# Four-slot staging for the Q/K split parts in the projection phase, with its batch loops unrolled and its semaphore counts rebased

A Trainium2 kernel in raw Bass, reviewed for correctness before it was run.

## The reference

~~~python
import numpy as np
import jax
import jax.numpy as jnp
def _softmax(x, axis=-1):
    return jax.nn.softmax(x, axis=axis)
def _gelu(x):
    return jax.nn.gelu(x, approximate=True)
def _silu(x):
    return jax.nn.silu(x)
def _sigmoid(x):
    return jax.nn.sigmoid(x)
def _layernorm(x, axis=-1, eps=1e-05):
    m = jnp.mean(x, axis=axis, keepdims=True)
    v = jnp.var(x, axis=axis, keepdims=True)
    return (x - m) / jnp.sqrt(v + eps)
def _scatter_add(tgt, idx, src, axis=0):
    return tgt.at[idx].add(src)
def _segment_sum(src, seg, n):
    return jax.ops.segment_sum(src, seg, n)
kernel_name = 'mk_seq_postln_d1_jaxref_r8_ee2948'
def setup_inputs(seed: int=0):
    np.random.seed(seed)
    _w = jnp.asarray
    def _L0_attn_setup():
        import jax, jax.numpy as jnp
        import numpy as np
        D_MODEL = 128
        N_HEADS = 16
        SEQ_LEN = 256
        BATCH = 4
        D_HEAD = D_MODEL // N_HEADS
        key = jax.random.key(seed)
        ks = jax.random.split(key, 5)
        s = 1.0 / np.sqrt(D_MODEL)
        x = jax.random.normal(ks[0], (BATCH, SEQ_LEN, D_MODEL), dtype=jnp.float32)
        W_qkv = jax.random.uniform(ks[1], (3 * D_MODEL, D_MODEL), jnp.float32, -s, s)
        b_qkv = jax.random.uniform(ks[2], (3 * D_MODEL,), jnp.float32, -s, s)
        W_o = jax.random.uniform(ks[3], (D_MODEL, D_MODEL), jnp.float32, -s, s)
        b_o = jax.random.uniform(ks[4], (D_MODEL,), jnp.float32, -s, s)
        return {'x': x, 'W_qkv': W_qkv, 'b_qkv': b_qkv, 'W_o': W_o, 'b_o': b_o}
    _L0_attn_in = _L0_attn_setup()
    def _L0_ffn_setup():
        import jax, jax.numpy as jnp
        import numpy as np
        B, T, D = (2, 256, 128)
        DCD = 512
        RET = 128
        NEXP = 512
        NKEYS = 64
        H = 4
        KPH = 8
        key = jax.random.key(seed)
        ks = jax.random.split(key, 10)
        s = lambda k, shape, scale: jax.random.normal(k, shape, jnp.float32) * scale
        return {'hidden_states': jax.random.normal(ks[0], (B, T, D), jnp.float32), 'Wg': s(ks[1], (D, DCD), 0.02), 'bg': jnp.zeros((DCD,), jnp.float32), 'Wu': s(ks[2], (D, DCD), 0.02), 'bu': jnp.zeros((DCD,), jnp.float32), 'Wd': s(ks[3], (DCD, D), 0.02), 'bd': jnp.zeros((D,), jnp.float32), 'Wq': s(ks[4], (D, RET * H), 0.02), 'keys': s(ks[5], (H, NKEYS, 2, RET // 2), 0.02), 'down_embed': s(ks[6], (NEXP, D), 0.02), 'up_embed': s(ks[7], (NEXP, D), 0.02)}
    _L0_ffn_in = _L0_ffn_setup()
    _d = {'L0_attn_x': _L0_attn_in['x'], 'L0_attn_W_qkv': _L0_attn_in['W_qkv'], 'L0_attn_b_qkv': _L0_attn_in['b_qkv'], 'L0_attn_W_o': _L0_attn_in['W_o'], 'L0_attn_b_o': _L0_attn_in['b_o'], 'L0_ffn_Wg': _L0_ffn_in['Wg'], 'L0_ffn_bg': _L0_ffn_in['bg'], 'L0_ffn_Wu': _L0_ffn_in['Wu'], 'L0_ffn_bu': _L0_ffn_in['bu'], 'L0_ffn_Wd': _L0_ffn_in['Wd'], 'L0_ffn_bd': _L0_ffn_in['bd'], 'L0_ffn_Wq': _L0_ffn_in['Wq'], 'L0_ffn_keys': _L0_ffn_in['keys'], 'L0_ffn_down_embed': _L0_ffn_in['down_embed'], 'L0_ffn_up_embed': _L0_ffn_in['up_embed']}
    _x0 = _d['L0_attn_x']
    _d['L0_attn_x'] = jax.random.normal(jax.random.fold_in(jax.random.key(seed), 1), (4, 1024, 128), dtype=_x0.dtype)
    del _x0
    return _d
def reference(L0_attn_x, L0_attn_W_qkv, L0_attn_b_qkv, L0_attn_W_o, L0_attn_b_o, L0_ffn_Wg, L0_ffn_bg, L0_ffn_Wu, L0_ffn_bu, L0_ffn_Wd, L0_ffn_bd, L0_ffn_Wq, L0_ffn_keys, L0_ffn_down_embed, L0_ffn_up_embed):
    def _L0_attn_ref(x, W_qkv, b_qkv, W_o, b_o):
        import jax, jax.numpy as jnp
        import numpy as np
        D_MODEL = 128
        N_HEADS = 16
        SEQ_LEN = 256
        BATCH = 4
        D_HEAD = D_MODEL // N_HEADS
        b, t, d = x.shape
        qkv = x @ W_qkv.T + b_qkv
        qkv = qkv.reshape(b, t, 3, N_HEADS, D_HEAD)
        Q, K, V = jnp.moveaxis(qkv, 2, 0)
        Q = Q.transpose(0, 2, 1, 3)
        K = K.transpose(0, 2, 1, 3)
        V = V.transpose(0, 2, 1, 3)
        scores = jnp.einsum('bhqd,bhkd->bhqk', Q, K) / np.sqrt(D_HEAD)
        causal = jnp.triu(jnp.full((t, t), -jnp.inf, dtype=scores.dtype), k=1)
        attn = jax.nn.softmax(scores + causal, axis=-1)
        O = jnp.einsum('bhqk,bhkd->bhqd', attn, V)
        O = O.transpose(0, 2, 1, 3).reshape(b, t, d)
        return O @ W_o.T + b_o
    def _L0_ffn_ref(hidden_states, Wg, bg, Wu, bu, Wd, bd, Wq, keys, down_embed, up_embed):
        import jax, jax.numpy as jnp
        import numpy as np
        B, T, D = (2, 256, 128)
        DCD = 512
        RET = 128
        NEXP = 512
        NKEYS = 64
        H = 4
        KPH = 8
        b, t, d = hidden_states.shape
        q = (hidden_states @ Wq).reshape(b, t, 2, H, RET // 2)
        sim = jnp.einsum('btphn,hkpn->pbthk', q, keys)
        sc, ix = jax.lax.top_k(sim, KPH)
        sx, sy = (sc[0], sc[1])
        ixx, ixy = (ix[0], ix[1])
        all_sc = (sx[..., :, None] + sy[..., None, :]).reshape(b, t, H, KPH * KPH)
        all_ix = (ixx[..., :, None] * NKEYS + ixy[..., None, :]).reshape(b, t, H, KPH * KPH)
        scores, pk = jax.lax.top_k(all_sc, KPH)
        idx = jnp.take_along_axis(all_ix, pk, axis=-1)
        de = down_embed[idx]
        ue = up_embed[idx]
        w = jnp.einsum('btd,bthkd->bthk', hidden_states, de)
        w = jax.nn.silu(w) * jax.nn.softmax(scores, axis=-1)
        experts_states = jnp.einsum('bthk,bthkd->btd', w, ue)
        mlp = jax.nn.silu(hidden_states @ Wg + bg) * (hidden_states @ Wu + bu) @ Wd + bd
        return mlp + experts_states
    x = L0_attn_x
    x = _layernorm(x + _L0_attn_ref(x, L0_attn_W_qkv, L0_attn_b_qkv, L0_attn_W_o, L0_attn_b_o), axis=-1)
    x = _layernorm(x + _L0_ffn_ref(x, L0_ffn_Wg, L0_ffn_bg, L0_ffn_Wu, L0_ffn_bu, L0_ffn_Wd, L0_ffn_bd, L0_ffn_Wq, L0_ffn_keys, L0_ffn_down_embed, L0_ffn_up_embed), axis=-1)
    return x
_drawn_inputs = setup_inputs
def setup_inputs(seed=0):
    import zlib
    import numpy as np
    out = dict(_drawn_inputs(seed))
    spreads = {'L0_ffn_bg': (0.0, 0.8), 'L0_ffn_bu': (0.0, 0.8), 'L0_ffn_bd': (0.0, 0.1)}
    factors = {'L0_ffn_Wg': 4.416,
     'L0_ffn_Wu': 4.35,
     'L0_ffn_Wd': 3.949,
     'L0_ffn_Wq': 8.0,
     'L0_ffn_keys': 8.0,
     'L0_ffn_down_embed': 7.049,
     'L0_ffn_up_embed': 7.42}
    for name, (base, spread) in spreads.items():
        noise = np.random.default_rng([zlib.crc32(name.encode()), seed]).standard_normal(out[name].shape)
        drawn = base * np.exp(spread * noise) if base else spread * noise
        out[name] = jnp.asarray(drawn.astype(out[name].dtype))
    for name, factor in factors.items():
        out[name] = (out[name] * factor).astype(out[name].dtype)
    return out
~~~

## The kernel before

This version passed the check below.

Parts that the change does not touch are left out, as marked.

~~~python
from contextlib import ExitStack
import concourse.bass as bass
from concourse import mybir
F32 = mybir.dt.float32
BF16 = mybir.dt.bfloat16
U32 = mybir.dt.uint32
ALU = mybir.AluOpType
ACT = mybir.ActivationFunctionType
AX = mybir.AxisListType
P = 128
BATCH, SEQ, D = 4, 1024, 128
HEADS, DH = 16, 8
TOKENS = BATCH * SEQ
TILES = TOKENS // P
CHUNK = 512
CHUNKS = TOKENS // CHUNK
TPC = CHUNK // P
HG = 4
GH = HEADS // HG
GROUPS = BATCH * HG
PARTS = 3
SPLIT_ROWS = PARTS * PARTS * DH
M_ROW = SPLIT_ROWS
VW = DH + 1
F = 512
FC = F // P
NEXP = 512
NK = 64
RH = 4
KPH = 8
XIN = NEXP // NK
EPS = 1e-5
SM_SCALE = float(DH) ** -0.5
BIG = 3.0e38
MARKED = 2.9e38
FAR = 1.0e38
UNITS = []
# ... lines 38 to 45 left out
NU = len(UNITS)
PIECES = [(_k, _a) for _k in range(NU) for _a in range(2)]
PPG = len(PIECES)
HALF_PIECES = sum(2 for _half, _at, _w in UNITS if _half == 0)
DIAG_UNITS = [k for k, (h, at, w) in enumerate(UNITS) if at[0][0] >= 4 * h]
SPG = NU * GH
MPG = len(DIAG_UNITS) * GH
MAXC = []
# ... lines 54 to 58 left out
CPG = len(MAXC)
AHEAD = 18
GROUP_ORDER = "xpxxpxsxxsxxsxxsxppxxsxsxxpxxxsspxxsxsxppxxsxxsxxxxxsspxsxxsxpxxsxsxpxssxxxpsxsxxsxs"
CARRIED = 4
COPY_AT = (12, 4)
X_SLOTS = 3
VG_AT = 41
FREE = 2
ONE = 1
S_BANK, O_BANK, X_BANK = 0, 4, 5
PV_START = 4
M_STEPS = 6
NCAND = 2 * KPH + 2 * (KPH - 2)
PE_ORDER = ("out3-1 hid1+1 sim3+1 sum+2 mix0 exp0+1 hid2+1 hid3+1 exp1+1 exp2+1 mix1 out0 out1 mix2 exp3+1 "
             "turn+2 mix3 sim0+2 out2 sim1+2 hid0+2 sim2+2").split()
ACT_ORDER = ("g0+1 cs2+1 sq-1 g1+1 e4 sp+2 e5 cs3+1 d0+1 g2+1 g3+1 d1+1 x0+1 e6 l0+1 e7 d2+1 d3+1 xt+2 e0+1 "
              "e1+1 cs0+2 x1+1 e2+1 l1+1 cs1+2 e3+1").split()
DVE_ORDER = ("w1-1 m6-1 nb0 m7-1 norm+1 w2-1 cand1 t1 w3-1 m0 m1 den1 m2 top0+1 m3 h0+1 nb1 h1+1 top1+1 m4 "
              "cand0+1 m5 top2+1 w0 h2+1 h3+1 fin-1 t0+1 top3+1 den0+1").split()
POOL_ORDER = ("s1 s2 add1-1 low0 rstd+1 add2-1 add3-1 low1 s3 weigh+2 s0+1 add0 pow-1").split()
FIRST_ROUND, LAST_ROUND = -2, CHUNKS
# ... lines 80 to 90 left out
RING_ITEMS = []
# ... lines 92 to 98 left out
RING_AT = {item: n for n, item in enumerate(RING_ITEMS)}
RING = 3
def by_act(n):
    return sum(item[0] != "up" for item in RING_ITEMS[:n + 1])
def by_dve(n):
    return sum(item[0] == "up" for item in RING_ITEMS[:n + 1])
def wait_alone(eng, signal, value, done):
    if not isinstance(value, int):
        value = eng.to_reg(value)
    eng.wait_ge(done, 1)
    eng.wait_ge(signal, value)
def build(nc, x, W_qkv, b_qkv, W_o, b_o, Wg, bg, Wu, bu, Wd, bd, Wq, keys, down, up, out):
    q_scr = nc.dram_tensor("q_scr", [GROUPS, GH, 5, DH, SEQ], BF16).ap()
    k_scr = nc.dram_tensor("k_scr", [GROUPS, GH, PARTS, DH, SEQ], BF16).ap()
    m_scr = nc.dram_tensor("m_scr", [GROUPS, P, PARTS * 32], BF16).ap()
    o_scr = nc.dram_tensor("o_scr", [GROUPS, P, SEQ], F32).ap()
    r_scr = nc.dram_tensor("r_scr", [BATCH, P, P], F32).ap()
    with ExitStack() as ctx:
        def sb(name, shape, dt=F32):
            return ctx.enter_context(nc.sbuf_tensor(name, shape, dt))
        def sem(name):
            return ctx.enter_context(nc.semaphore(name))
        ps = ctx.enter_context(nc.psum_tensor("ps", [P, 8, 512], F32))
# ... lines 122 to 149 left out
        v_ready = sem("v_ready")
        q_read = sem("q_read")
        v_read = sem("v_read")
        r_made = sem("r_made")
        p2_made = sem("p2_made")
        p3_made = sem("p3_made")
        qk_stored = [sem(f"qk_stored{u}") for u in range(2)]
        p3_stored = [sem(f"p3_stored{u}") for u in range(2)]
        pads_made = sem("pads_made")
        xop_loaded = [sem(f"xop_loaded{u}") for u in range(2)]
        sop_loaded = [sem(f"sop_loaded{u}") for u in range(2)]
        mrow_loaded = [sem(f"mrow_loaded{u}") for u in range(2)]
        mx_ready = sem("mx_ready")
        mx_read = sem("mx_read")
# ... lines 164 to 222 left out
        def load_att(eng, c):
            b, u = divmod(c, 2)
            rows = o_scr[b * HG:(b + 1) * HG].rearrange("g (h r) t -> (g h) r t", r=32)
            eng.dma_start(attO[:, u, :], rows[:, 0:DH, CHUNK * u:CHUNK * (u + 1)]).then_inc(att_loaded[u], 16)
            each = r_scr[b].rearrange("(h k) t -> h (k t)", k=SEQ // P)[:, CHUNK * u:CHUNK * (u + 1)]
            eng.dma_start(rcpB[:, u, :], each.unsqueeze(1).broadcast_to([HEADS, DH, CHUNK])).then_inc(att_loaded[u], 16)
        operands = ctx.enter_context(ExitStack())
        vaug = operands.enter_context(nc.sbuf_tensor("vaug", [P, GROUPS, SEQ // P, GH, VW], F32))
        qs = operands.enter_context(nc.sbuf_tensor("qs", [P, 2, 2, PARTS, CHUNK], BF16))
        Qx, Kx, Qa, Ka = [operands.enter_context(nc.sbuf_tensor(name, [P, 2, GH, SEQ], BF16))
                          for name in ("Qx", "Kx", "Qa", "Ka")]
        def q_part(b, u, s):
            return q_scr[bass.ds(b * HG, HG), :, s, :, CHUNK * u:CHUNK * (u + 1)].rearrange("n h d t -> (n h) d t")
        def k_part(b, u, s):
            return k_scr[bass.ds(b * HG, HG), :, s, :, CHUNK * u:CHUNK * (u + 1)].rearrange("n h d t -> (n h) d t")
        def load_parts(eng, qdst, kdst, g, done):
# ... lines 239 to 242 left out
                eng.dma_start(kdst[rows * r:rows * (r + 1), :, :],
                              k_scr[g].rearrange("n h s d t -> (n s d) h t")).then_inc(done, 16)
        STORES = 6
        def store_parts(sp, b):
            for u in range(2):
                sp.wait_ge(p2_made, 4 * b + 2 * u + 2)
                for s in (0, 1, 3, 4):
                    sp.dma_start(q_part(b, u, s), qs[:, u, 0, s % PARTS, :]).then_inc(qk_stored[u], 16)
                for s in (0, 1):
                    sp.dma_start(k_part(b, u, s), qs[:, u, 1, s, :]).then_inc(qk_stored[u], 16)
        with ExitStack() as phase:
            def sa(name, shape, dt=F32):
                return phase.enter_context(nc.sbuf_tensor(name, shape, dt))
            wqkv_nat = sa("wqkv_nat", [P, 3, P])
            wo_nat = sa("wo_nat", [P, P])
            down_nat = sa("down_nat", [P, FC, D])
# ... lines 259 to 263 left out
            xT = sa("xT", [P, 2, CHUNK])
            qf = sa("qf", [P, 2, 2, CHUNK])
            rf = sa("rf", [P, 2, 2, CHUNK])
            with nc.Block() as block:
                @block.sync
                def _(sp):
                    for signal in (*qk_stored, v_ready, p3_made, s_ready, *o_stored, o_read):
                        sp.sem_inc(signal, ONE)
                    sp.dma_start(down_nat[:], down.rearrange("(c p) d -> p c d", p=P)).then_inc(prep_loaded, 16)
                    sp.dma_start(wq_nat[:], Wq).then_inc(prep_loaded, 16)
                    sp.dma_start(wo_nat[:], W_o).then_inc(prep_loaded, 16)
                    sp.wait_ge(kbd_zeroed, 1)
                    for p in range(2):
# ... lines 277 to 283 left out
                    sp.dma_start(up_sb[:], up.rearrange("(c p) d -> p c d", p=P)).then_inc(wts_loaded, 16)
                    for i, bias in enumerate((bg, bu)):
                        sp.dma_start(bgu[:, i, :], bias.rearrange("(c p) -> p c", p=P),
                                     allow_slow_non_contiguous=True).then_inc(wts_loaded, 16)
                    sp.dma_start(bd_col[:], bd.rearrange("(p o) -> p o", o=1),
                                 allow_slow_non_contiguous=True).then_inc(wts_loaded, 16)
                    with sp.Fori(0, BATCH - 1) as b:
                        store_parts(sp, b)
                    for u in range(2):
                        sp.wait_ge(qk_stored[u], STORES * 16 + ONE)
                        sp.wait_ge(p3_stored[u], 32)
                    sp.wait_ge(pads_made, 2)
                    load_parts(sp, Qx[:, 0], Kx[:, 0], bass.ds(0, 1), xop_loaded[0])
                    sp.wait_ge(wts_loaded, 16 * 7)
                @block.gpsimd
                def _(pool):
# ... lines 300 to 303 left out
                    pool.memset(kbdT[:], 0.0).then_inc(kbd_zeroed, 1)
                    pool.memset(vaug[:], 1.0).then_inc(consts_made, 1)
                    pool.memset(mhalf[:], -0.5)
                    pool.wait_ge(consts_made, 2)
                    pool.tensor_scalar(center[:], ident[:], -1.0 / D, None, ALU.add).then_inc(consts_made, 1)
                    pool.memset(Kx[:], 0.0).then_inc(pads_made, 1)
                    def third_parts(b, store=True):
                        for u in range(2):
                            if not isinstance(b, int) or b > 0:
                                pool.wait_ge(p3_stored[u], 32 * b)
                            for w in range(2):
                                pool.wait_ge(p2_made, 4 * b + 2 * u + w + 1)
                                pool.tensor_tensor(qs[:, u, w, 2, :], rf[:, u, w, :], qs[:, u, w, 1, :],
                                                   ALU.subtract).then_inc(p3_made, 1)
                            if not store:
                                continue
                            pool.wait_ge(p3_made, 4 * b + 2 * u + 2 + ONE)
                            pool.dma_start(q_part(b, u, 2), qs[:, u, 0, 2, :]).then_inc(p3_stored[u], 16)
                            pool.dma_start(k_part(b, u, 2), qs[:, u, 1, 2, :]).then_inc(p3_stored[u], 16)
                    third_parts(0)
                    with pool.Fori(1, BATCH - 1) as b:
                        third_parts(b)
                    third_parts(BATCH - 1, store=False)
                @block.scalar
                def _(act):
                    act.dma_start(wqkv_nat[:], W_qkv.rearrange("(c p) d -> p c d", p=P)).then_inc(wqkv_loaded, 16)
                    bqkv = b_qkv.rearrange("(w p) -> p w", w=3)
                    act.dma_start(bqk[:], bqkv[:, 0:2], allow_slow_non_contiguous=True).then_inc(wqkv_loaded, 16)
                    act.dma_start(bo_col[:], b_o.rearrange("(p o) -> p o", o=1),
                                  allow_slow_non_contiguous=True).then_inc(wqkv_loaded, 16)
                    act.dma_start(bv_row[:], b_qkv.rearrange("(w d) -> w d", w=3)[2:3, :].broadcast_to([P, D])).then_inc(wqkv_loaded, 16)
                    for u in range(2):
                        act.dma_start(xin[:, u, :, :], x_chunks[u]).then_inc(x_loaded[u], 16)
                    def turned_weights(n, bank, dst):
                        act.wait_ge(wT_ready, n)
                        src = ps[:, bank, 0:dst.free_size()]
                        if len(dst.shape) == 3:
                            src = src.rearrange("p (a b) -> p a b", b=P)
                        act.activation(dst, src, ACT.Copy).then_inc(wT_read, 1)
                    turned_weights(1, 0, WqkvT[:, :, :])
                    act.wait_ge(wqkv_loaded, 64)
                    act.sem_inc(q_read, 2 * FREE)
                    def first_parts(b, more):
                        for u in range(2):
                            if more:
                                act.wait_ge(xT_ready, 2 * b + u + 1)
                                act.dma_start(xin[:, u, :, :], x_chunks[bass.ds(2 * b + u + 2, 1)].rearrange(
                                    "c p t d -> (c p) t d")).then_inc(x_loaded[u], 16)
                            act.wait_ge(xT_read, 2 * b + u + 1 + FREE)
                            act.activation(xbT[:, 2 * b + u, :] if isinstance(b, int) else
                                           xbT[:, bass.ds(2 * b + u, 1), :].rearrange("p c t -> p (c t)"),
                                           xT[:, u, :], ACT.Identity, bias=bo_col[:, 0:1]).then_inc(xb_made, 1)
                            act.wait_ge(qk_stored[u], STORES * 16 * b + ONE)
                            for w in range(2):
                                act.wait_ge(qk_ready, 4 * b + 2 * u + w + 1)
                                act.activation(qf[:, u, w, :], ps[:, 2 + 2 * w + u, :], ACT.Identity,
                                               bias=bqk[:, w:w + 1])
                                act.activation(qs[:, u, w, 0, :], ps[:, 2 + 2 * w + u, :], ACT.Identity,
                                               bias=bqk[:, w:w + 1]).then_inc(q_read, 1)
                    with act.Fori(0, BATCH - 1) as b:
                        first_parts(b, True)
                    first_parts(BATCH - 1, False)
                    for n, (bank, dst) in enumerate(((1, WoC[:, :]), (2, downT[:, :]), (3, WqT[:, :, :]),
                                                     (4, kbd[:, :, :]), (5, Wsim[:, :, :]))):
                        turned_weights(n + 2, bank, dst)
                @block.tensor
                def _(pe):
                    pe.wait_ge(consts_made, 2)
# ... lines 372 to 375 left out
                    pe.wait_ge(wT_read, 1)
                    def turn(b, u):
                        n = 2 * b + u
                        pe.wait_ge(x_loaded[u], 16 * b + 16)
                        pe.wait_ge(xT_read, n + 1)
                        for t in range(TPC):
                            mm = pe.transpose(ps[:, u, P * t:P * (t + 1)], xin[:, u, t, :], ident[:])
                        mm.then_inc(xT_ready, 1)
                    def project(b, u):
                        n = 2 * b + u
                        pe.wait_ge(xT_read, n + 1 + FREE)
                        for w in range(2):
                            pe.wait_ge(q_read, 2 * n + w + 1)
                            pe.matmul(ps[:, 2 + 2 * w + u, :], WqkvT[:, w, :], xT[:, u, :],
                                      start=True, stop=True).then_inc(qk_ready, 1)
                        pe.wait_ge(v_read, n + 1)
                        for t in range(TPC):
                            mm = pe.matmul(ps[:, 6 + u, P * t:P * (t + 1)], xT[:, u, P * t:P * (t + 1)],
                                           WqkvT[:, 2, :], start=True, stop=True)
                        mm.then_inc(v_ready, 1)
                    turn(0, 0)
                    with pe.Fori(0, BATCH - 1) as b:
                        turn(b, 1)
                        project(b, 0)
                        turn(b + 1, 0)
                        project(b, 1)
                    turn(BATCH - 1, 1)
                    project(BATCH - 1, 0)
                    project(BATCH - 1, 1)
                    pe.wait_ge(xT_read, 2 * BATCH + FREE)
                    pe.wait_ge(q_read, 4 * BATCH + 2 * FREE)
                    pe.wait_ge(prep_loaded, 16 * 11)
                    pe.wait_ge(consts_made, 4)
                    pe.matmul(ps[:, 1, 0:P], wo_nat[:], center[:], start=True, stop=True).then_inc(wT_ready, 1)
                    for bank, blocks in ((2, [down_nat[:, c, :] for c in range(4)]),
                                         (3, [wq_nat[:, P * c:P * (c + 1)] for c in range(4)]),
# ... lines 412 to 420 left out
                def _(dve):
                    dve.sem_inc(xT_read, FREE)
                    dve.sem_inc(v_read, FREE)
                    dve.memset(Qx[:], 0.0).then_inc(pads_made, 1)
                    dve.wait_ge(consts_made, 3)
                    dve.wait_ge(wqkv_loaded, 64)
                    def copy_turned(b, u):
                        n = 2 * b + u
                        dve.wait_ge(xT_ready, n + 1)
                        if not isinstance(b, int) or b > 0:
                            dve.wait_ge(v_ready, n - 1 + ONE)
                            dve.wait_ge(xb_made, n - 1)
                        dve.tensor_copy(xT[:, u, :], ps[:, u, :]).then_inc(xT_read, 1)
                    def split(b, u):
                        n = 2 * b + u
                        for w in range(2):
                            dve.wait_ge(q_read, 2 * n + w + 1 + 2 * FREE)
                            dve.wait_ge(p3_made, 4 * b + ONE)
                            dve.tensor_tensor(rf[:, u, w, :], qf[:, u, w, :], qs[:, u, w, 0, :],
                                              ALU.subtract).then_inc(r_made, 1)
                            dve.wait_ge(r_made, 2 * n + w + 1)
                            dve.tensor_copy(qs[:, u, w, 1, :], rf[:, u, w, :]).then_inc(p2_made, 1)
                        dve.wait_ge(v_ready, n + 1 + ONE)
                        for t in range(TPC):
                            dst = vaug[:, bass.ds(b * HG, HG), TPC * u + t, :, 0:DH]
                            last = dve.tensor_tensor(dst, ps[:, 6 + u, P * t:P * (t + 1)].rearrange(
                                "p (g h d) -> p g h d", g=HG, d=DH), bv_row[:].rearrange(
                                "p (g h d) -> p g h d", g=HG, d=DH), ALU.add)
                        last.then_inc(v_read, 1)
                    copy_turned(0, 0)
                    copy_turned(0, 1)
                    with dve.Fori(0, BATCH - 1) as b:
                        for u in range(2):
                            split(b, u)
                            copy_turned(b + 1, u)
                    split(BATCH - 1, 0)
                    split(BATCH - 1, 1)
        with ExitStack() as phase:
            def sa(name, shape, dt=F32):
                return phase.enter_context(nc.sbuf_tensor(name, shape, dt))
# ... lines 461 to 469 left out
            with nc.Block() as block:
                @block.sync
                def _(sp):
                    def m_rows(g, u, reg):
# ... lines 474 to 477 left out
                        for blk in range(4):
                            dst = Qa[M_ROW:M_ROW + PARTS, u, :, :].rearrange(
                                "s h (i b r) -> s b (h i) r", b=4, r=32)[:, blk]
                            sp.dma_start(dst, src[blk]).then_inc(mrow_loaded[u], 16)
                    load_parts(sp, Qx[:, 1], Kx[:, 1], bass.ds(1, 1), xop_loaded[1])
                    store_parts(sp, BATCH - 1)
                    for u in range(2):
                        sp.wait_ge(p3_made, 4 * (BATCH - 1) + 2 * u + 2 + ONE)
                        sp.dma_start(q_part(BATCH - 1, u, 2), qs[:, u, 0, 2, :]).then_inc(qk_stored[u], 16)
                        sp.dma_start(k_part(BATCH - 1, u, 2), qs[:, u, 1, 2, :]).then_inc(qk_stored[u], 16)
                    sp.wait_ge(pads_made, 5)
                    load_parts(sp, Qa[:, 0], Ka[:, 0], bass.ds(0, 1), sop_loaded[0])
                    for u in range(2):
                        sp.wait_ge(qk_stored[u], STORES * 16 * BATCH + 32 + ONE)
                        sp.wait_ge(p3_stored[u], 32 * (BATCH - 1))
                    m_rows(0, 0, bass.ds(0, 1))
                    def store_o(n, half):
                        sp.wait_ge(o_read, 2 * n + half + 1 + ONE)
                        sp.dma_start(o_scr[bass.ds(n, 1), :, CHUNK * half:CHUNK * (half + 1)].rearrange(
                            "n p t -> (n p) t"), Os[:, half, :]).then_inc(o_stored[half], 16)
                    def load_next_max(n, u):
                        sp.wait_ge(mx_read, CPG * (n - 1))
                        load_parts(sp, Qx[:, u], Kx[:, u], bass.ds(n, 1), xop_loaded[u])
                    def group(n, u, ahead):
                        sp.wait_ge(s_ready, SPG * n + ONE)
                        load_parts(sp, Qa[:, 1 - u], Ka[:, 1 - u], bass.ds(n + 1, 1), sop_loaded[1 - u])
                        store_o(n, 0)
# ... lines 505 to 515 left out
                    for half in range(2):
                        sp.wait_ge(o_stored[half], 16 * HG * (BATCH - 1) + ONE)
                    for b in range(BATCH - 1):
                        load_dens(sp, b)
# ... lines 520 to 528 left out
                def _(pool):
# ... lines 530 to 535 left out
                    def group(n):
                        for r, k in enumerate(DIAG_UNITS):
                            step = UNITS[k][1][1][3]
                            for hh in range(GH):
                                wait_alone(pool, exp_done, SPG * n + GH * k + hh + 1 + FREE, pads_made)
                                diag = probs[:, k % 2, hh, 0:2 * step].rearrange("p (a c) -> p a c", a=2)[:, :, 0:P]
                                pool.affine_select(out=diag, in_=diag, compare_op=ALU.is_ge, fill=0.0, base=0,
# ... lines 543 to 546 left out
                def _(act):
                    act.sem_inc(exp_done, FREE)
                    def copy_out(n, half):
                        act.wait_ge(pv_done, PPG * n + (HALF_PIECES if half == 0 else PPG) + PV_START)
                        act.wait_ge(o_stored[half], 16 * n + ONE)
                        act.activation(Os[:, half, :], ps[:, O_BANK, :], ACT.Copy).then_inc(o_read, 1)
                    def group(n):
                        for e in range(SPG):
# ... lines 555 to 560 left out
                            if hh == 0:
                                act.wait_ge(pv_done, PPG * n + 2 * (k - 1) + PV_START)
                            act.wait_ge(s_ready, SPG * n + e + 1 + ONE)
                            bank = S_BANK + 2 * (e % 2)
                            act.activation(probs[:, k % 2, hh, 0:width],
# ... lines 566 to 572 left out
                def _(pe):
                    pe.sem_inc(pv_done, PV_START)
                    def max_chunk(base, f, u, load):
                        i, part, hh, c0, c1 = MAXC[f]
                        if f == 0:
                            pe.wait_ge(xop_loaded[u], load)
                        if not (isinstance(base, int) and base + f < X_SLOTS):
                            pe.wait_ge(mx_read, base + f + 1 - X_SLOTS)
                        pe.matmul(ps[:, X_BANK + f % X_SLOTS, 0:c1 - c0], Qx[:, u, hh, P * i:P * (i + 1)],
                                  Kx[:, u, hh, c0:c1], start=True, stop=True).then_inc(mx_ready, 1)
                    def products(n, u, r):
                        k, place = PIECES[r]
                        half, tiles, width = UNITS[k]
                        if r == 0:
                            pe.wait_ge(o_read, 2 * n + ONE)
                            pe.wait_ge(v_staged, n + 3)
                        if r == HALF_PIECES:
                            pe.wait_ge(o_read, 2 * n + 1 + ONE)
                        if place == 0 and k in DIAG_UNITS:
                            pe.wait_ge(masked, MPG * n + GH * (DIAG_UNITS.index(k) + 1))
                        elif place == 0:
                            pe.wait_ge(exp_done, SPG * n + GH * (k + 1) + FREE)
                        j, q0, w, off = tiles[place]
                        for hh in range(GH):
                            mm = pe.matmul(ps[32 * hh:32 * hh + VW, O_BANK, q0 - CHUNK * half:q0 - CHUNK * half + w],
                                           Vg[:, u, j, hh, :], probs[:, k % 2, hh, off:off + w],
                                           start=(j == 0), stop=(j == 4 * half + 3), skip_group_check=True)
                        mm.then_inc(pv_done, 1)
                    def scores(n, u, e, load):
                        k, hh = divmod(e, GH)
                        if e == 0:
                            pe.wait_ge(sop_loaded[u], 6 * 16 * load)
                            pe.wait_ge(mrow_loaded[u], 4 * 16 * load)
                        pe.wait_ge(exp_done, SPG * n + e + 1)
                        for j, q0, w, off in UNITS[k][1]:
                            bank = S_BANK + 2 * (e % 2) + off // CHUNK
                            mm = pe.matmul(ps[:, bank, off % CHUNK:off % CHUNK + w], Ka[:, u, hh, P * j:P * (j + 1)],
                                           Qa[:, u, hh, q0:q0 + w], start=True, stop=True)
                        mm.then_inc(s_ready, 1)
                    for f in range(CPG):
                        max_chunk(0, f, 0, 6 * 16)
                    for f in range(AHEAD):
                        max_chunk(CPG, f, 1, 6 * 16)
                    def group(n, u, turn, last):
                        e = f = r = 0
                        for step in GROUP_ORDER:
                            if step == "s":
                                scores(n, u, e, turn + 1)
                                e += 1
# ... lines 622 to 625 left out
                                    products(n - 1, 1 - u, PPG - CARRIED + r)
                                r += 1
                            else:
                                if f + AHEAD < CPG and last < 2:
                                    max_chunk(CPG * (n + 1), f + AHEAD, 1 - u, 0)
                                elif f + AHEAD >= CPG and last < 1:
                                    max_chunk(CPG * (n + 2), f + AHEAD - CPG, u, 6 * 16 * (turn + 2))
                                f += 1
                    group(0, 0, 0, 0)
                    group(1, 1, 0, 0)
                    with pe.Fori(0, GROUPS // 2 - 2) as i:
                        for u in range(2):
                            group(2 * i + 2 + u, u, i + 1, 0)
# ... lines 639 to 643 left out
                def _(dve):
                    dve.memset(ps[:, O_BANK, :], 0.0).then_inc(v_staged, 1)
                    dve.memset(mx[:], -BIG).then_inc(v_staged, 1)
                    dve.tensor_copy(Vg[:, 0, :, :, :], vaug[:, 0, :, :, :]).then_inc(v_staged, 1)
                    dve.wait_ge(v_staged, 3)
                    dve.wait_ge(pads_made, 3)
                    def max_chunk(base, f):
                        i, part, hh, c0, c1 = MAXC[f]
                        w = c1 - c0
# ... lines 653 to 663 left out
                    def split_max(g):
                        c = M_STEPS * g
                        dve.wait_ge(mx_read, CPG * (g + 1))
                        dve.tensor_tensor(mm_[:].rearrange("p (h i) -> p h i", h=GH), mx[:, :, :, 0], mx[:, :, :, 1],
                                          ALU.max).then_inc(m_chain, 1)
# ... lines 669 to 704 left out
                    for i, w in enumerate((Wd_sb, up_sb)):
                        dve.wait_ge(wsum_made, i + 1)
                        dve.scalar_tensor_tensor(out=w[:], in0=wsum[:, i, :].unsqueeze(2).broadcast_to([P, FC, D]),
                                                 scalar=-1.0 / D, in1=w[:], op0=ALU.mult,
                                                 op1=ALU.add).then_inc(wsum_made, 1)
                    dve.wait_ge(dn_loaded, 16 * HG * (BATCH - 1))
                    dve.reciprocal(dn[:, 0:BATCH - 1, :], dn[:, 0:BATCH - 1, :]).then_inc(rcp_made, 1)
        operands.close()
        with ExitStack() as phase:
            def sa(name, shape, dt=F32):
                return phase.enter_context(nc.sbuf_tensor(name, shape, dt))
# ... lines 716 to 725 left out
            V = sa("V", [P, 2, TPC * RH, KPH])
            cand = sa("cand", [P, TPC * RH, NCAND])
            T = sa("T", [P, 2, TPC * RH, KPH])
# ... lines 729 to 732 left out
            S = sa("S", [P, TPC, RH, NEXP])
            A = sa("A", [P, TPC, RH, NEXP])
# ... lines 735 to 740 left out
            PRH = 2 * RH
            TURN, RING_BANK, AT, OUT, E_BANK = 0, 1, 4, 5, 6
            LAST = CHUNKS - 1
# ... lines 744 to 747 left out
            with nc.Block() as block:
                @block.sync
                def _(sp):
                    for half in range(2):
                        sp.wait_ge(o_stored[half], 16 * GROUPS + ONE)
                    load_dens(sp, BATCH - 1)
                    sp.wait_ge(rcp_made, 2)
# ... lines 755 to 815 left out
                def _(act):
                    act.activation(eps_col[:], mhalf[:, 0:1], ACT.Copy, bias=EPS, scale=0.0).then_inc(consts_made, 1)
                    def spread(c, bank, which, made, done, var):
                        act.wait_ge(made, c + 1 if which == 0 else TPC * (c + 1))
                        for t in range(TPC):
                            if t >= 2 or c > 0:
# ... lines 822 to 825 left out
                        act.activation(veps[:, which, c % 2, :], ss[:, which, c % 2, :], ACT.Identity,
                                       bias=eps_col[:, 0:1]).then_inc(var, 1)
                    def spread1(c):
                        spread(c, TURN, 0, y_ready, sq_done, var_ready)
                    def spread2(c):
                        spread(c, OUT, 1, out_ready, sq2_done, var2_ready)
                    def x1_turned(c):
# ... lines 833 to 838 left out
                        act.activation(x1bT[:, c % 3, :], ps[:, TURN, :], ACT.Identity,
                                       bias=bd_col[:, 0:1]).then_inc(x1T_copied, 1)
                    def copy_sim(c, t):
                        act.wait_ge(ring_ready, RING_AT["sim", c, t] + 1)
# ... lines 843 to 846 left out
                    def exps(c, g):
# ... lines 848 to 850 left out
                        for hd in range(g % 2 * 2, g % 2 * 2 + 2):
# ... lines 852 to 855 left out
                            act.activation(ps[:, E_BANK + k % 2, :], S[:, t, hd, :], ACT.Exp,
                                           bias=nb[:, c % 2, j:j + 1]).then_inc(e_ready, 1)
                    def exps8(c, p):
                        these = slice(PRH * p, PRH * (p + 1))
# ... lines 860 to 865 left out
                    def gates(c, f):
# ... lines 867 to 869 left out
                        act.activation(gate[:, f, :], ring(("gate", c, f)), ACT.Silu,
                                       bias=bgu[:, 0, f:f + 1]).then_inc(ring_act, 1)
                    def experts(c, k):
                        act.wait_ge(ring_ready, RING_AT["down", c, k] + 1)
# ... lines 874 to 886 left out
                def _(pe):
# ... lines 888 to 893 left out
                    def first_sum(c):
                        pe.wait_ge(attnT_ready, c + 1)
                        if c == 0:
                            pe.wait_ge(xb_made, CHUNKS)
                        if c > 0:
                            pe.wait_ge(x1T_copied, 2 * c)
# ... lines 900 to 908 left out
                    def sims(c, t):
                        pe.wait_ge(x1T_copied, 2 * c + 2)
                        freed(("sim", c, t))
                        pe.matmul(ring(("sim", c, t)), x1T[:, c % 2, tiles(t)], Wsim[:].rearrange("p a b -> p (a b)"),
                                  start=True, stop=True).then_inc(ring_ready, 1)
                    def hidden(c, f):
                        pe.wait_ge(x1T_copied, 2 * c + 2)
                        for what, w in (("gate", Wg_sb), ("up", Wu_sb)):
                            freed((what, c, f))
                            pe.matmul(ring((what, c, f)), w[:, tiles(f)], x1T[:, c % 2, :],
                                      start=True, stop=True).then_inc(ring_ready, 1)
                    def experts(c, k):
                        pe.wait_ge(x1T_copied, 2 * c + 2)
                        freed(("down", c, k))
                        pe.matmul(ring(("down", c, k)), downT[:, tiles(k)], x1T[:, c % 2, :],
                                  start=True, stop=True).then_inc(ring_ready, 1)
                    def combine(c, t):
                        m = TPC * c + t
# ... lines 927 to 952 left out
                def _(dve):
                    def normalise(c):
# ... lines 955 to 957 left out
                        if c == 1:
                            dve.wait_ge(dn_loaded, 16 * HG * BATCH)
                            dve.reciprocal(dn[:, BATCH - 1, :], dn[:, BATCH - 1, :]).then_inc(rcp_made, 1)
                        dve.tensor_tensor(x1[:], ps[:, TURN, :].rearrange("p (t d) -> p t d", t=TPC),
# ... lines 962 to 999 left out
                    def masks(c, g):
# ... lines 1001 to 1015 left out
                        dve.tensor_reduce(A[:, t, 0, NEXP - 1:NEXP], near[:, t, :], AX.X, ALU.add,
                                          negate=True).then_inc(a_ready, 1)
                    def weights(c, t):
                        dve.wait_ge(at_ready, TPC * c + t + 1)
# ... lines 1020 to 1038 left out
_INS = ["L0_attn_x", "L0_attn_W_qkv", "L0_attn_b_qkv", "L0_attn_W_o", "L0_attn_b_o", "L0_ffn_Wg", "L0_ffn_bg",
        "L0_ffn_Wu", "L0_ffn_bu", "L0_ffn_Wd", "L0_ffn_bd", "L0_ffn_Wq", "L0_ffn_keys", "L0_ffn_down_embed",
        "L0_ffn_up_embed"]
_OUTS = [((4, 1024, 128), "float32")]
def kernel(**inputs):
# ... lines 1044 to 1049 left out
    for name in _INS:
        a = _np.ascontiguousarray(inputs[name])
        arrays[f"in_{name}_dram"] = a
        args.append(nc.dram_tensor(f"in_{name}_dram", a.shape, _mybir.dt.from_np(a.dtype), kind="ExternalInput").ap())
    for i, (shape, dtype) in enumerate(_OUTS):
        dt = _mybir.dt.from_np(_np.dtype(dtype))
        args.append(nc.dram_tensor(f"out_{i}_dram", shape, dt, kind="ExternalOutput").ap())
# ... lines 1057 to 1061 left out
~~~

## The change

The projection phase stages three bf16 parts of Q and K in `qs` before storing them to DRAM. The change deepens `qs` from two slots to four, with one `qk_stored` and one `p3_stored` semaphore per slot, so a chunk waits for the stores of four chunks earlier instead of two. The short batch loops of this phase become Python loops, so first-use waits are left out and the `ONE` offsets on `qk_stored`, `v_ready` and `p3_made` go away. `qf` and `rf` stay two deep and get per-chunk guards through `r_made` and `p3_made`.

~~~diff
--- before.py
+++ after.py
@@ -63,8 +63,10 @@
 COPY_AT = (12, 4)
 X_SLOTS = 3
 VG_AT = 41
 FREE = 2
+QS = 4
+LOADS = 6
 ONE = 1
 S_BANK, O_BANK, X_BANK = 0, 4, 5
 PV_START = 4
 M_STEPS = 6
@@ -152,10 +154,10 @@
         v_read = sem("v_read")
         r_made = sem("r_made")
         p2_made = sem("p2_made")
         p3_made = sem("p3_made")
-        qk_stored = [sem(f"qk_stored{u}") for u in range(2)]
-        p3_stored = [sem(f"p3_stored{u}") for u in range(2)]
+        qk_stored = [sem(f"qk_stored{u}") for u in range(QS)]
+        p3_stored = [sem(f"p3_stored{u}") for u in range(QS)]
         pads_made = sem("pads_made")
         xop_loaded = [sem(f"xop_loaded{u}") for u in range(2)]
         sop_loaded = [sem(f"sop_loaded{u}") for u in range(2)]
         mrow_loaded = [sem(f"mrow_loaded{u}") for u in range(2)]
@@ -227,9 +229,9 @@
             each = r_scr[b].rearrange("(h k) t -> h (k t)", k=SEQ // P)[:, CHUNK * u:CHUNK * (u + 1)]
             eng.dma_start(rcpB[:, u, :], each.unsqueeze(1).broadcast_to([HEADS, DH, CHUNK])).then_inc(att_loaded[u], 16)
         operands = ctx.enter_context(ExitStack())
         vaug = operands.enter_context(nc.sbuf_tensor("vaug", [P, GROUPS, SEQ // P, GH, VW], F32))
-        qs = operands.enter_context(nc.sbuf_tensor("qs", [P, 2, 2, PARTS, CHUNK], BF16))
+        qs = operands.enter_context(nc.sbuf_tensor("qs", [P, QS, 2, PARTS, CHUNK], BF16))
         Qx, Kx, Qa, Ka = [operands.enter_context(nc.sbuf_tensor(name, [P, 2, GH, SEQ], BF16))
                           for name in ("Qx", "Kx", "Qa", "Ka")]
         def q_part(b, u, s):
             return q_scr[bass.ds(b * HG, HG), :, s, :, CHUNK * u:CHUNK * (u + 1)].rearrange("n h d t -> (n h) d t")
@@ -245,12 +247,13 @@
         STORES = 6
         def store_parts(sp, b):
             for u in range(2):
                 sp.wait_ge(p2_made, 4 * b + 2 * u + 2)
+                slot = (2 * b + u) % QS
                 for s in (0, 1, 3, 4):
-                    sp.dma_start(q_part(b, u, s), qs[:, u, 0, s % PARTS, :]).then_inc(qk_stored[u], 16)
+                    sp.dma_start(q_part(b, u, s), qs[:, slot, 0, s % PARTS, :]).then_inc(qk_stored[slot], 16)
                 for s in (0, 1):
-                    sp.dma_start(k_part(b, u, s), qs[:, u, 1, s, :]).then_inc(qk_stored[u], 16)
+                    sp.dma_start(k_part(b, u, s), qs[:, slot, 1, s, :]).then_inc(qk_stored[slot], 16)
         with ExitStack() as phase:
             def sa(name, shape, dt=F32):
                 return phase.enter_context(nc.sbuf_tensor(name, shape, dt))
             wqkv_nat = sa("wqkv_nat", [P, 3, P])
@@ -266,9 +269,9 @@
             rf = sa("rf", [P, 2, 2, CHUNK])
             with nc.Block() as block:
                 @block.sync
                 def _(sp):
-                    for signal in (*qk_stored, v_ready, p3_made, s_ready, *o_stored, o_read):
+                    for signal in (s_ready, *o_stored, o_read):
                         sp.sem_inc(signal, ONE)
                     sp.dma_start(down_nat[:], down.rearrange("(c p) d -> p c d", p=P)).then_inc(prep_loaded, 16)
                     sp.dma_start(wq_nat[:], Wq).then_inc(prep_loaded, 16)
                     sp.dma_start(wo_nat[:], W_o).then_inc(prep_loaded, 16)
@@ -286,12 +289,12 @@
                         sp.dma_start(bgu[:, i, :], bias.rearrange("(c p) -> p c", p=P),
                                      allow_slow_non_contiguous=True).then_inc(wts_loaded, 16)
                     sp.dma_start(bd_col[:], bd.rearrange("(p o) -> p o", o=1),
                                  allow_slow_non_contiguous=True).then_inc(wts_loaded, 16)
-                    with sp.Fori(0, BATCH - 1) as b:
+                    for b in range(BATCH - 1):
                         store_parts(sp, b)
                     for u in range(2):
-                        sp.wait_ge(qk_stored[u], STORES * 16 + ONE)
+                        sp.wait_ge(qk_stored[u], STORES * 16)
                         sp.wait_ge(p3_stored[u], 32)
                     sp.wait_ge(pads_made, 2)
                     load_parts(sp, Qx[:, 0], Kx[:, 0], bass.ds(0, 1), xop_loaded[0])
                     sp.wait_ge(wts_loaded, 16 * 7)
@@ -306,25 +309,23 @@
                     pool.memset(mhalf[:], -0.5)
                     pool.wait_ge(consts_made, 2)
                     pool.tensor_scalar(center[:], ident[:], -1.0 / D, None, ALU.add).then_inc(consts_made, 1)
                     pool.memset(Kx[:], 0.0).then_inc(pads_made, 1)
-                    def third_parts(b, store=True):
+                    for b in range(BATCH):
                         for u in range(2):
-                            if not isinstance(b, int) or b > 0:
-                                pool.wait_ge(p3_stored[u], 32 * b)
+                            n = 2 * b + u
+                            if b > 1:
+                                pool.wait_ge(p3_stored[n % QS], 32)
                             for w in range(2):
-                                pool.wait_ge(p2_made, 4 * b + 2 * u + w + 1)
-                                pool.tensor_tensor(qs[:, u, w, 2, :], rf[:, u, w, :], qs[:, u, w, 1, :],
+                                pool.wait_ge(p2_made, 2 * n + w + 1)
+                                pool.tensor_tensor(qs[:, n % QS, w, 2, :], rf[:, u, w, :], qs[:, n % QS, w, 1, :],
                                                    ALU.subtract).then_inc(p3_made, 1)
-                            if not store:
-                                continue
-                            pool.wait_ge(p3_made, 4 * b + 2 * u + 2 + ONE)
-                            pool.dma_start(q_part(b, u, 2), qs[:, u, 0, 2, :]).then_inc(p3_stored[u], 16)
-                            pool.dma_start(k_part(b, u, 2), qs[:, u, 1, 2, :]).then_inc(p3_stored[u], 16)
-                    third_parts(0)
-                    with pool.Fori(1, BATCH - 1) as b:
-                        third_parts(b)
-                    third_parts(BATCH - 1, store=False)
+                            if b < BATCH - 1:
+                                pool.wait_ge(p3_made, 2 * n + 2)
+                                pool.dma_start(q_part(b, u, 2), qs[:, n % QS, 0, 2, :]).then_inc(
+                                    p3_stored[n % QS], 16)
+                                pool.dma_start(k_part(b, u, 2), qs[:, n % QS, 1, 2, :]).then_inc(
+                                    p3_stored[n % QS], 16)
                 @block.scalar
                 def _(act):
                     act.dma_start(wqkv_nat[:], W_qkv.rearrange("(c p) d -> p c d", p=P)).then_inc(wqkv_loaded, 16)
                     bqkv = b_qkv.rearrange("(w p) -> p w", w=3)
@@ -342,28 +343,26 @@
                         act.activation(dst, src, ACT.Copy).then_inc(wT_read, 1)
                     turned_weights(1, 0, WqkvT[:, :, :])
                     act.wait_ge(wqkv_loaded, 64)
                     act.sem_inc(q_read, 2 * FREE)
-                    def first_parts(b, more):
+                    for b in range(BATCH):
                         for u in range(2):
-                            if more:
-                                act.wait_ge(xT_ready, 2 * b + u + 1)
-                                act.dma_start(xin[:, u, :, :], x_chunks[bass.ds(2 * b + u + 2, 1)].rearrange(
-                                    "c p t d -> (c p) t d")).then_inc(x_loaded[u], 16)
-                            act.wait_ge(xT_read, 2 * b + u + 1 + FREE)
-                            act.activation(xbT[:, 2 * b + u, :] if isinstance(b, int) else
-                                           xbT[:, bass.ds(2 * b + u, 1), :].rearrange("p c t -> p (c t)"),
-                                           xT[:, u, :], ACT.Identity, bias=bo_col[:, 0:1]).then_inc(xb_made, 1)
-                            act.wait_ge(qk_stored[u], STORES * 16 * b + ONE)
+                            n = 2 * b + u
+                            if b < BATCH - 1:
+                                act.wait_ge(xT_ready, n + 1)
+                                act.dma_start(xin[:, u, :, :], x_chunks[n + 2]).then_inc(x_loaded[u], 16)
+                            act.wait_ge(xT_read, n + 1 + FREE)
+                            act.activation(xbT[:, n, :], xT[:, u, :], ACT.Identity, bias=bo_col[:, 0:1]).then_inc(xb_made, 1)
+                            if b > 1:
+                                act.wait_ge(qk_stored[n % QS], STORES * 16)
                             for w in range(2):
-                                act.wait_ge(qk_ready, 4 * b + 2 * u + w + 1)
+                                act.wait_ge(qk_ready, 2 * n + w + 1)
+                                if b > 0:
+                                    act.wait_ge(r_made, 2 * (n - 2) + w + 1)
                                 act.activation(qf[:, u, w, :], ps[:, 2 + 2 * w + u, :], ACT.Identity,
                                                bias=bqk[:, w:w + 1])
-                                act.activation(qs[:, u, w, 0, :], ps[:, 2 + 2 * w + u, :], ACT.Identity,
+                                act.activation(qs[:, n % QS, w, 0, :], ps[:, 2 + 2 * w + u, :], ACT.Identity,
                                                bias=bqk[:, w:w + 1]).then_inc(q_read, 1)
-                    with act.Fori(0, BATCH - 1) as b:
-                        first_parts(b, True)
-                    first_parts(BATCH - 1, False)
                     for n, (bank, dst) in enumerate(((1, WoC[:, :]), (2, downT[:, :]), (3, WqT[:, :, :]),
                                                      (4, kbd[:, :, :]), (5, Wsim[:, :, :]))):
                         turned_weights(n + 2, bank, dst)
                 @block.tensor
@@ -393,9 +392,9 @@
                             mm = pe.matmul(ps[:, 6 + u, P * t:P * (t + 1)], xT[:, u, P * t:P * (t + 1)],
                                            WqkvT[:, 2, :], start=True, stop=True)
                         mm.then_inc(v_ready, 1)
                     turn(0, 0)
-                    with pe.Fori(0, BATCH - 1) as b:
+                    for b in range(BATCH - 1):
                         turn(b, 1)
                         project(b, 0)
                         turn(b + 1, 0)
                         project(b, 1)
@@ -426,31 +425,32 @@
                     dve.wait_ge(wqkv_loaded, 64)
                     def copy_turned(b, u):
                         n = 2 * b + u
                         dve.wait_ge(xT_ready, n + 1)
-                        if not isinstance(b, int) or b > 0:
-                            dve.wait_ge(v_ready, n - 1 + ONE)
+                        if b > 0:
+                            dve.wait_ge(v_ready, n - 1)
                             dve.wait_ge(xb_made, n - 1)
                         dve.tensor_copy(xT[:, u, :], ps[:, u, :]).then_inc(xT_read, 1)
                     def split(b, u):
                         n = 2 * b + u
                         for w in range(2):
                             dve.wait_ge(q_read, 2 * n + w + 1 + 2 * FREE)
-                            dve.wait_ge(p3_made, 4 * b + ONE)
-                            dve.tensor_tensor(rf[:, u, w, :], qf[:, u, w, :], qs[:, u, w, 0, :],
+                            if b > 0:
+                                dve.wait_ge(p3_made, 2 * (n - 2) + w + 1)
+                            dve.tensor_tensor(rf[:, u, w, :], qf[:, u, w, :], qs[:, n % QS, w, 0, :],
                                               ALU.subtract).then_inc(r_made, 1)
                             dve.wait_ge(r_made, 2 * n + w + 1)
-                            dve.tensor_copy(qs[:, u, w, 1, :], rf[:, u, w, :]).then_inc(p2_made, 1)
-                        dve.wait_ge(v_ready, n + 1 + ONE)
+                            dve.tensor_copy(qs[:, n % QS, w, 1, :], rf[:, u, w, :]).then_inc(p2_made, 1)
+                        dve.wait_ge(v_ready, n + 1)
                         for t in range(TPC):
-                            dst = vaug[:, bass.ds(b * HG, HG), TPC * u + t, :, 0:DH]
+                            dst = vaug[:, b * HG:(b + 1) * HG, TPC * u + t, :, 0:DH]
                             last = dve.tensor_tensor(dst, ps[:, 6 + u, P * t:P * (t + 1)].rearrange(
                                 "p (g h d) -> p g h d", g=HG, d=DH), bv_row[:].rearrange(
                                 "p (g h d) -> p g h d", g=HG, d=DH), ALU.add)
                         last.then_inc(v_read, 1)
                     copy_turned(0, 0)
                     copy_turned(0, 1)
-                    with dve.Fori(0, BATCH - 1) as b:
+                    for b in range(BATCH - 1):
                         for u in range(2):
                             split(b, u)
                             copy_turned(b + 1, u)
                     split(BATCH - 1, 0)
@@ -481,16 +481,20 @@
                             sp.dma_start(dst, src[blk]).then_inc(mrow_loaded[u], 16)
                     load_parts(sp, Qx[:, 1], Kx[:, 1], bass.ds(1, 1), xop_loaded[1])
                     store_parts(sp, BATCH - 1)
                     for u in range(2):
-                        sp.wait_ge(p3_made, 4 * (BATCH - 1) + 2 * u + 2 + ONE)
-                        sp.dma_start(q_part(BATCH - 1, u, 2), qs[:, u, 0, 2, :]).then_inc(qk_stored[u], 16)
-                        sp.dma_start(k_part(BATCH - 1, u, 2), qs[:, u, 1, 2, :]).then_inc(qk_stored[u], 16)
+                        sp.wait_ge(p3_made, 4 * (BATCH - 1) + 2 * u + 2)
+                        sp.dma_start(q_part(BATCH - 1, u, 2), qs[:, (2 * BATCH - 2 + u) % QS, 0, 2, :]).then_inc(
+                            qk_stored[(2 * BATCH - 2 + u) % QS], 16)
+                        sp.dma_start(k_part(BATCH - 1, u, 2), qs[:, (2 * BATCH - 2 + u) % QS, 1, 2, :]).then_inc(
+                            qk_stored[(2 * BATCH - 2 + u) % QS], 16)
                     sp.wait_ge(pads_made, 5)
                     load_parts(sp, Qa[:, 0], Ka[:, 0], bass.ds(0, 1), sop_loaded[0])
                     for u in range(2):
-                        sp.wait_ge(qk_stored[u], STORES * 16 * BATCH + 32 + ONE)
-                        sp.wait_ge(p3_stored[u], 32 * (BATCH - 1))
+                        for slot, stores in ((u, 2 * STORES), (u + 2, 2 * STORES + 2)):
+                            sp.wait_ge(qk_stored[slot], 16 * stores)
+                        sp.wait_ge(p3_stored[u], 64)
+                        sp.wait_ge(p3_stored[u + 2], 32)
                     m_rows(0, 0, bass.ds(0, 1))
                     def store_o(n, half):
                         sp.wait_ge(o_read, 2 * n + half + 1 + ONE)
                         sp.dma_start(o_scr[bass.ds(n, 1), :, CHUNK * half:CHUNK * (half + 1)].rearrange(
@@ -600,20 +604,20 @@
                         mm.then_inc(pv_done, 1)
                     def scores(n, u, e, load):
                         k, hh = divmod(e, GH)
                         if e == 0:
-                            pe.wait_ge(sop_loaded[u], 6 * 16 * load)
+                            pe.wait_ge(sop_loaded[u], LOADS * 16 * load)
                             pe.wait_ge(mrow_loaded[u], 4 * 16 * load)
                         pe.wait_ge(exp_done, SPG * n + e + 1)
                         for j, q0, w, off in UNITS[k][1]:
                             bank = S_BANK + 2 * (e % 2) + off // CHUNK
                             mm = pe.matmul(ps[:, bank, off % CHUNK:off % CHUNK + w], Ka[:, u, hh, P * j:P * (j + 1)],
                                            Qa[:, u, hh, q0:q0 + w], start=True, stop=True)
                         mm.then_inc(s_ready, 1)
                     for f in range(CPG):
-                        max_chunk(0, f, 0, 6 * 16)
+                        max_chunk(0, f, 0, LOADS * 16)
                     for f in range(AHEAD):
-                        max_chunk(CPG, f, 1, 6 * 16)
+                        max_chunk(CPG, f, 1, LOADS * 16)
                     def group(n, u, turn, last):
                         e = f = r = 0
                         for step in GROUP_ORDER:
                             if step == "s":
@@ -628,9 +632,9 @@
                             else:
                                 if f + AHEAD < CPG and last < 2:
                                     max_chunk(CPG * (n + 1), f + AHEAD, 1 - u, 0)
                                 elif f + AHEAD >= CPG and last < 1:
-                                    max_chunk(CPG * (n + 2), f + AHEAD - CPG, u, 6 * 16 * (turn + 2))
+                                    max_chunk(CPG * (n + 2), f + AHEAD - CPG, u, LOADS * 16 * (turn + 2))
                                 f += 1
                     group(0, 0, 0, 0)
                     group(1, 1, 0, 0)
                     with pe.Fori(0, GROUPS // 2 - 2) as i:
~~~

## The check

The check is the build for the chip, then a run in the instruction-level simulator with its race detector on. The run must end, and the outputs must be finite and agree with the reference within bounds. The ways it can end:

A. it passes
B. a data race: two accesses to the same memory (SBUF, PSUM or DRAM) that nothing orders, a PSUM bank conflict among them
C. a semaphore race: a wait that different increments can meet, or an increment or clear that is not ordered with a wait and can change what the wait sees
D. deadlock or hang: instructions wait on each other for ever, whether the build finds the cycle, the simulator stops, or the run times out
E. NaN or inf turns up in an output or on the way
F. wrong values: finite, but they differ from the reference by more than the check allows
G. a read of memory that was never written or still holds another tile's data, or an access out of bounds
H. the build refuses the kernel: no space, an operand or instruction that the hardware rules do not allow, or a check of the builder such as low-precision accumulation
I. the chip stops the program with an error

## The review, before the run

Chunks are n = 2b+u = 0..7, and slots are n % 4, so slots 0 and 1 serve n = 0,4 and 1,5, and slots 2 and 3 serve n = 2,6 and 3,7.

**`qs` reuse.**
- Part 0 is written by ScalarE. From b = 2 it waits `qk_stored[n % QS] >= 96`, which is exactly the six stores of n-4.
- Part 1 is written by VectorE after `q_read >= 2n+w+1+4`, so it inherits that wait. Its other old reader is Pool at n-4, covered by `p3_made >= 2*(n-2)+w+1`.
- Part 2 is written by Pool after `p3_stored[n % QS] >= 32`, the two stores of n-4. For n = 6,7 these come from n = 2,3, which do store because b = 1 < 3.

**Two-deep buffers next to the four-deep one.** This is where such a change usually breaks, because the old store wait also protected `qf`.
- `qf[:, u, w]` is now guarded by `act.wait_ge(r_made, 2 * (n - 2) + w + 1)`, and `r_made` rises once per (n, w) after the read.
- `rf[:, u, w]` is read by the VectorE copy and by Pool's subtract. `p3_made >= 2*(n-2)+w+1` covers both, since Pool first waited for that copy's `p2_made`.
- `xT` is still guarded by `v_ready >= n-1` and `xb_made >= n-1`, meaning chunk n-2 is finished.

**Offsets.** `v_ready`, `p3_made` and `qk_stored` lose the `ONE` increment, and every visible wait on them loses it too. The last chunks wait `p3_made` 14 and 16, and 16 is the total. `s_ready`, `o_stored` and `o_read` keep their increment and their waits. No new wait has value 0; the smallest is 1, at n = 2.

**Final counts.**
- `qk_stored[0,1]` reach 12 stores = 192. `qk_stored[2,3]` reach 12 plus the two part-2 stores of n = 6,7 = 224.
- `p3_stored[0,1]` reach 64 and `p3_stored[2,3]` reach 32.
- The waits before `m_rows(0, 0, ...)` name these totals exactly.

**The end of the first block.** `sp.wait_ge(qk_stored[u], STORES * 16)` runs after the stores of n = 4,5 have been issued on the same semaphores. Those increments cannot stand in for n = 0,1. They are issued after `p2_made` for n = 4,5, which follows ScalarE's own wait for 96. `p3_stored[u] >= 32` is closed the same way by Pool's wait. Groups 0 and 1 belong to batch 0, so the early `load_parts` calls need only these stores.

**PSUM.** Banks 0 and 1 are guarded by `xT_read`, 2 to 5 by `q_read`, 6 and 7 by `v_read`. Each permits a write only after chunk n-2 was read. The prep matmuls wait for the totals 10 and 20, which are reached.

**Deadlock.**
- TensorE runs turn 0, turn 1, project 0, turn 2, project 1, and so on. turn(n+2) needs copy(n) and the `xin` load that ScalarE issues after finishing n-1, which needs project(n-1), earlier in TensorE's order.
- VectorE's split(n) needs ScalarE n and Pool n-2.
- SP's stores in `store_parts` need only `p2_made`.
- No cycle appears.

**Shapes and constants.** `x_chunks[n + 2]` has the form already used as `x_chunks[u]`. `vaug[:, b * HG:(b + 1) * HG, ...]` equals the old `bass.ds` slice. `LOADS` is the old 6. The arithmetic is unchanged.

**Space.** This deserves the least trust, because many allocations are left out. `qs` grows from 12 to 24 KiB per partition. `operands` becomes 24 + 18 + 64 = 106 KiB. Persistent tensors look like about 45 KiB, and the attention phase at most about 40 KiB if `probs` is fp32. That gives about 191 KiB, against the roughly 208 KiB usable that the Trainium skill's SBUF page states. The last phase opens after `operands.close()`. Four more semaphores are minor.

Chances: A 0.88, B 0.03, C 0.02, D 0.02, E 0.005, F 0.01, G 0.005, H 0.025, I 0.005.

Forecast: A

## The result

The version passed the check. It also gave the right result on a Trainium2 chip.

## Which parts matter

Each of these was run through the same check:

- the change without its part at lines 231 to 270 (from `qs = operands.enter_context(nc.sbuf_tensor("qs", [P, 2, 2, PARTS, CHUN`) of the kernel before: was refused by the build ("IndexError: index 2 for dimension 1 is out of range [0, 2) for [128, 2, 2, 3, 512]. Note bass does not support negative indexing. /   line 1060, in kernel: build(nc, *args) /   line 300, in build: @block.gpsimd")
- the change without its part at lines 452 to 492 (from `with dve.Fori(0, BATCH - 1) as b:`) of the kernel before: was refused by the build ("ValueError: Cannot take boolean of RuntimeValue at compile time! Try & or | instead /   line 1057, in kernel: build(nc, *args) /   line 419, in build: @block.vector")

## Why

The check settles that the build accepted the version, that it ran to the end without a reported race, and that its values were right. The rest is read from the code.

**Slot reuse in `qs`.** With n = 2b + u from 0 to 7, a slot returns four chunks later.
- ScalarE writes part 0 of n = 4 to 7 only after `act.wait_ge(qk_stored[n % QS], STORES * 16)`, which is 96, the six stores of n-4.
- Those increments cannot come from chunk n's own stores. SP issues them after `p2_made` for n, and that count follows ScalarE's wait through `q_read`.
- Pool's `pool.wait_ge(p3_stored[n % QS], 32)` works the same way for part 2.
- A likely slip was to keep the old product with b. At n = 4 Pool would wait for 64 while only the 32 of n = 0 can arrive, since n = 4's own stores come later in Pool's code. That would hang (not run).

**`rf`, still two deep.** Pool reads `rf[:, u, w, :]` for n-2 while VectorE moves on to n. The only order between them is `dve.wait_ge(p3_made, 2 * (n - 2) + w + 1)`. The store waits do not help here: SP's stores wait for `p2_made`, not for Pool, and `p3_stored` is waited on by Pool itself. The kernel before also used `p3_made` here, as `4 * b + ONE`. Dropping this line would let VectorE overwrite `rf` under Pool's read (not run).

**`qf`, also two deep.** ScalarE's new `act.wait_ge(r_made, 2 * (n - 2) + w + 1)` orders its write after VectorE's read of n-2. A second path exists. VectorE runs `split` of n-2, which itself waits on `r_made`, before `copy_turned` of n. ScalarE already waits for that copy with `act.wait_ge(xT_read, n + 1 + FREE)`. By this reading the new wait is a safeguard; removing it was not run.

**Rebased counts.** `v_ready`, `p3_made` and `qk_stored` lose the start value `ONE`, and every visible wait on them loses it too.
- Had the last `p3_made` wait kept it, SP would wait for 17 out of 16 increments for ever (not run).
- Had the start value stayed while the waits dropped it, `dve.wait_ge(v_ready, n + 1)` would pass one chunk early and let VectorE read PSUM before the V matmuls of project(n) are done (not run).
- The totals before `m_rows(0, 0, bass.ds(0, 1))` fit: 12 stores on slots 0 and 1, 14 on slots 2 and 3, with `p3_stored` at 64 and 32.

**The runs with a part left out.**
- Without lines 231 to 270, `qs` stays two deep, and Pool's index `n % QS` reaches 2. The build refuses with "index 2 for dimension 1 is out of range [0, 2) for [128, 2, 2, 3, 512]".
- Without lines 452 to 492, `dve.Fori` stays. Its b is a runtime value, and `if b > 0:` cannot be decided: "Cannot take boolean of RuntimeValue at compile time!".

The first run shows that the depth and the indices belong together, the second that the `if` needs VectorE's loop unrolled. Both stopped in the build, so neither tests a semaphore count or an ordering.

**Space.** The build accepted the deeper `qs`, 24 KiB per partition against 12. How much room is left is not shown. Nor is any change in speed.

## On a chip

The version also gave the right result on a Trainium2 chip, but one right result does not cover every timing of the stores. The Trainium skill's page on DMA says that engine completions of a later DMA can fill the count meant for an earlier one on a shared semaphore; the code avoids this because a later chunk's stores on a slot's semaphore are issued only after the wait for 96 or 32 has passed, and the last waits are for the totals.

## The review in hindsight

The forecast was right. The deciding step was to separate the four-deep `qs` from the two-deep buffers beside it: "This is where such a change usually breaks, because the old store wait also protected `qf`." It then found a line for each of `qf`, `rf` and `xT`. The second strong step was to ask whether the stores of n = 4 and 5 could meet SP's wait for 96, and to close it through `p2_made` and ScalarE's own wait.

One statement is too narrow. The review credits the protection of `qf` to the `r_made` wait alone. The wait on `xT_read` already implies it, because VectorE finishes `split` of n-2 before `copy_turned` of n. This does not affect the forecast.

The space estimate rested on rough figures for allocations that are left out; the build then showed that the kernel fits, though not those figures.

## What to carry to other kernels

When one buffer in a pipeline is made deeper, list the neighbours that keep their old depth and find for each the wait that still covers its last reader, because the waits on the deeper buffer now reach further back. When semaphores are split per slot, recount each wait by the increments of that slot alone. When a start value is removed, change every wait on that semaphore with it. A bare Python `if` on the value of a `Fori` loop index is refused, as the refused build showed: unroll the loop, or keep a guard such as the old `not isinstance(b, int) or b > 0`.
